# A change to a kernel

A Trainium2 kernel in raw Bass. Each change is traced through the code before it is run; then its result is given, and at the end why.

## The inputs

The reference program's inputs, by name, type and shape:

~~~text
x: float32 [8, 128, 512]
itok_B_0_15: int32 [8]
condB_coeff: float32 [8]
itok_B_3_7: int32 [8]
itok_B_0_2: int32 [8]
mask_Bx4096x4096_ik1: int32 [8, 512, 512]
L0_cond_W: float32 [512, 512]
L0_cond_lora_A: float32 [16, 512, 16]
L0_cond_lora_B: float32 [16, 16, 512]
L1_cond_W: float32 [512, 512]
L1_cond_b: float32 [512]
L2_cond_A: float32 [8, 512, 16]
L2_cond_B: float32 [8, 16, 512]
L3_cond_W: float32 [512, 512]
L3_cond_lora_A: float32 [5, 512, 32]
L3_cond_lora_B_w: float32 [512, 32]
~~~

## The kernel

This version passes the check below. Parts that the changes do not touch are left out, as marked.

~~~python
from contextlib import ExitStack
import concourse.bass as bass
from concourse import mybir
F32 = mybir.dt.float32
F32R = mybir.dt.float32r
I32 = mybir.dt.int32
ALU = mybir.AluOpType
ACT = mybir.ActivationFunctionType
def build(nc, x, idx0, coeff, idx2, idx3, mask, W0, A0, B0, W1, bias, A2, B2, W3, A3, Bw, out):
    P = 128
    NB, S, D = x.shape
    C = D // P
    PAIRS = NB // 2
    R0 = A0.shape[2]
    R2 = A2.shape[2]
    R3 = A3.shape[2]
    HALF = P // 2
    assert S == P and R0 == 16 and R2 == 16 and R3 == 32 and NB * R2 == P
    ctx = ExitStack()
    with ctx:
        def sb(name, shape, dt=F32):
            return ctx.enter_context(nc.sbuf_tensor(name, shape, dt))
        def ps(name, shape):
            return ctx.enter_context(nc.psum_tensor(name, shape, F32))
        def sem(name):
            return ctx.enter_context(nc.semaphore(name))
        def f32(ap):
            return ap.bitcast(F32)
        x_nat = sb("x_nat", [P, 2, 2, D])
        stage_a = sb("stage_a", [P, C, D])
        stage_b = sb("stage_b", [P, C, D])
        w0_hi, w0_lo = sb("w0_hi", [P, C, D], F32R), sb("w0_lo", [P, C, D], F32R)
        w1_t = sb("w1_t", [P, C, D])
        w3_hi, w3_lo = sb("w3_hi", [P, C, D], F32R), sb("w3_lo", [P, C, D], F32R)
        xt_hi, xt_lo = sb("xt_hi", [P, C, 2 * P], F32R), sb("xt_lo", [P, C, 2 * P], F32R)
        pair_a = sb("pair_a_hi", [P, C, 2 * P], F32R), sb("pair_a_lo", [P, C, 2 * P], F32R)
# ... lines 37 to 42 stand in the diff
        mix = sb("mix", [P, 2, C, D])
        m_hi, m_lo = sb("m_hi", [P, 2, C, D], F32R), sb("m_lo", [P, 2, C, D], F32R)
        a0 = sb("a0", [P, C, NB, R0])
        b2 = sb("b2", [P, D])
        a3 = sb("a3", [P, C, NB * R3])
        a0_st = sb("a0_st", [P, C, NB, 2, 2, R0], F32R)
        b0 = sb("b0", [P, D])
        b0_hi, b0_lo = sb("b0_hi", [P, 2, D], F32R), sb("b0_lo", [P, 2, D], F32R)
        xr = sb("xr", [P, 2 * P], F32R)
        xr_st = sb("xr_st", [P, 2 * P], F32R)
        a2_hi, a2_lo = sb("a2_hi", [P, C, P], F32R), sb("a2_lo", [P, C, P], F32R)
        d_hi, d_lo = sb("d_hi", [P, C, NB, HALF], F32R), sb("d_lo", [P, C, NB, HALF], F32R)
        uw_st = sb("uw_st", [P, 2, P], F32R)
        bw_t = sb("bw_t", [P, D])
        h_t = sb("h_t", [P, 2, P])
        same = sb("same", [P, 2, P])
        g_hl = sb("g_hl", [P, 2, D], F32R)
        up = sb("up", [P, 2, 2, D], F32R)
        ident = sb("ident", [P, P])
        bias_bc = sb("bias_bc", [P, D])
        c_bc = sb("c_bc", [P, NB])
        c_two = sb("c_two", [P, NB])
        c_neg = sb("c_neg", [P, NB])
        lo_row = sb("lo_row", [P, 1])
        idx_sb = sb("idx_sb", [1, 3, NB], I32)
        a2 = a0[:].rearrange("p c b r -> p c (b r)")
        bw_nat = x2_nat[:, 1, 0:C * R3].rearrange("p (q r) -> p q r", q=C)
        bw_rep = x2_nat[:, 0, :].rearrange("p (q n) -> p q n", q=C)
        p_tr = [ps(f"p_tr{i}", [P, D]) for i in range(2)]
        p_l0 = ps("p_l0", [P, C, 2 * P])
        p_l1 = ps("p_l1", [P, D])
        p_dn = ps("p_dn", [P, 2, 2 * P])
        p_out = [ps(f"p_out{i}", [P, D]) for i in range(2)]
        in_idx0, in_idx, bw_ok = sem("in_idx0"), sem("in_idx"), sem("bw_ok")
        in_small, in_bw = sem("in_small"), sem("in_bw")
        in_x = [sem(f"in_x{i}") for i in range(2)]
# ... lines 79 to 114 stand in the diff
            return sum(k in BOTH for k, _ in USES[:n + 1])
        block = ctx.enter_context(nc.Block())
        def sample_indices(engine, t, last):
            _, regs = nc.values_load_multi_w_load_instructions(
                idx_sb[0:1, t, :], engines=[engine], min_val=0, max_val=last)
            return regs
        @block.sync
        def _(sp):
            def load_x(p):
                if p >= 2:
                    sp.wait_ge(tr_full, use("x", 2 * (p - 2) + 1) + 1)
                sp.dma_start(x_nat[:, p % 2], x[2 * p:2 * p + 2].rearrange("b t d -> t b d")).then_inc(in_x[p % 2], 16)
            def load_mask(b):
                if b >= 2:
                    sp.wait_ge(ml_ok, 2 * (b - 1))
                sp.dma_start(mix[:, b % 2].bitcast(I32), mask[b].rearrange("(c p) o -> p c o", p=P)).then_inc(in_mask[b % 2], 16)
            sp.dma_start(idx_sb[0:1, 0, :], idx0.rearrange("(a n) -> a n", a=1)).then_inc(in_idx0, 16)
# ... lines 132 to 165 stand in the diff
            for i in range(C):
                sp.wait_ge(stored[i], 16 * len(range(i, NB - 2, C)))
            sp.wait_ge(stored_last, 32)
        @block.gpsimd
        def _(pool):
            pool.memset(ident[:], 0.0).then_inc(zero_ok, 1)
            pool.wait_ge(zero_ok, 1)
            pool.affine_select(out=ident[:], in_=ident[:], compare_op=ALU.not_equal, fill=1.0, base=0,
                               pattern=[[-1, P]], channel_multiplier=1).then_inc(ident_ok, 1)
            pool.wait_ge(in_idx0, 16)
            i0 = sample_indices(mybir.EngineType.Pool, 0, B0.shape[0] - 1)
            def load_b0(p):
                if p >= 1:
                    pool.wait_ge(b0l_ok, p)
                for s in range(2):
                    pool.dma_start(b0[s * HALF:(s + 1) * HALF],
                                   B0[bass.ds(i0[2 * p + s], 1)].to_broadcast([4, R0, D])).then_inc(in_b0, 16)
            load_b0(0)
            pool.memset(f32(xr_st[:]), 0.0).then_inc(const_ok, 1)
            pool.memset(lo_row[:], 0.0).then_inc(const_ok, 1)
            pool.wait_ge(const_ok, 2)
            for s in range(2):
                pool.memset(lo_row[s * HALF + 32:s * HALF + 64], -1.0).then_inc(const_ok, 1)
            pool.wait_ge(in_small, 32)
            pool.wait_ge(const_ok, 4)
            pool.tensor_scalar(c_two[:], c_bc[:], 2.0, None, ALU.mult).then_inc(const_ok, 1)
            pool.tensor_scalar(c_neg[:], c_bc[:], -1.0, None, ALU.mult).then_inc(const_ok, 1)
            load_b0(1)
# ... lines 194 to 199 stand in the diff
            pool.memset(f32(up[:]), 0.0).then_inc(zero_ok, 1)
            pool.wait_ge(zero_ok, 5)
            for step, side in enumerate((1, -1)):
                for g in range(2):
                    pool.affine_select(out=same[:, g, :].rearrange("p (b r) -> p b r", r=R2),
                                       in_=same[:, g, :].rearrange("p (b r) -> p b r", r=R2),
                                       compare_op=ALU.is_ge, fill=0.0,
                                       base=side * 4 * g * R3 + (R3 - 1 if side < 0 else 0),
                                       pattern=[[-side * R3, NB], [0, R2]],
# ... lines 209 to 211 left out
            def load_up(p):
                if p >= 1:
                    pool.wait_ge(out_full, 2 * p)
                for s in range(2):
                    b = 2 * p + s
                    for h in range(2):
                        pool.dma_start(f32(up[h * HALF:h * HALF + R2, s]),
                                       f32(g_hl[b * R2:(b + 1) * R2, :, :])).then_inc(in_up, 16)
            load_b0(2)
            pool.wait_ge(gl_ok, 1)
            load_up(0)
            load_b0(3)
            for p in range(1, PAIRS):
                load_up(p)
                for b in (2 * p - 2, 2 * p - 1):
                    pool.wait_ge(out_ok, b + 1)
# ... lines 228 to 238 stand in the diff
                n = use(kind, b)
                act.wait_ge(tr_full, n + 1)
                s = b % 2
                cp(dst[:, :, s * P:(s + 1) * P], p_tr[n % 2][:].rearrange("p (c t) -> p c t", c=C)).then_inc(tr_act, 1)
            def x1_high(p, h):
                act.wait_ge(l0_full, 2 * p + h + 1)
                cp(x1_of(p)[0][:, 2 * h:2 * h + 2, :], p_l0[:, 2 * h:2 * h + 2, :]).then_inc(x1h_ok, 1)
            def b0_high(p):
                act.wait_ge(in_b0, 32 * (p + 1))
# ... lines 248 to 271 stand in the diff
                rows = slice(s * HALF, (s + 1) * HALF)
# ... lines 273 to 373 stand in the diff
            out_copy(NB - 1)
        @block.vector
        def _(dve):
            def lo(o, full, hi):
                return nc.vector.tensor_tensor(o, full, f32(hi), ALU.subtract)
            def transposed_lo(kind, b, hi, dst):
                n = use(kind, b)
                dve.wait_ge(tr_act, n + 1)
                cols = slice((b % 2) * P, (b % 2 + 1) * P)
                lo(dst[:, :, cols], p_tr[n % 2][:].rearrange("p (c t) -> p c t", c=C), hi[:, :, cols]).then_inc(tr_dve, 1)
            def x1_low(p, h):
                dve.wait_ge(x1h_ok, 2 * p + h + 1)
                at = slice(2 * h, 2 * h + 2)
                hi, low = x1_of(p)
                lo(low[:, at], p_l0[:, at], hi[:, at]).then_inc(x1l_ok, 1)
            def b0_low(p):
                dve.wait_ge(b0h_ok, p + 1)
                lo(b0_lo[:, p % 2], b0[:], b0_hi[:, p % 2]).then_inc(b0l_ok, 1)
            def xr_stack(p):
                dve.wait_ge(xr_ok, p + 1)
                for s in range(2):
                    rows, cols = slice(s * HALF, (s + 1) * HALF), slice(s * P, (s + 1) * P)
# ... lines 396 to 413 stand in the diff
            def uw_low(b):
                s = b % 2
                dve.wait_ge(uwh_ok, b + 1)
                rows, other = slice(s * HALF, (s + 1) * HALF), slice((1 - s) * HALF, (2 - s) * HALF)
# ... lines 418 to 433 stand in the diff
                   p_tr[n % 2][:].rearrange("p (c b r) -> p (c b) r", c=C, r=R2),
                   d_hi[:, :, :, 0:R2].rearrange("p c b r -> p (c b) r")).then_inc(tr_dve, 1)
                dve.wait_ge(ht_full, 1)
# ... lines 437 to 495 stand in the diff
                    x2_bias(2 * p + 1)
                    xr_stack(p + 1)
                    m_low(2 * p + 2)
                    mix_weights(2 * p + 3)
# ... lines 500 to 506 stand in the diff
                    x2_bias(2 * p + 1)
                transposed_lo("x2", 2 * p, *x2_of(p))
                transposed_lo("x2", 2 * p + 1, *x2_of(p))
                if p + 2 < PAIRS:
# ... lines 511 to 518 stand in the diff
            uw_low(NB - 1)
        @block.tensor
        def _(pe):
            mm = nc.tensor.matmul
            def bank_free(n):
                if n >= 2:
                    pe.wait_ge(tr_act, n - 1)
                    if dve_reads(n - 2):
                        pe.wait_ge(tr_dve, dve_reads(n - 2))
            def transpose4(kind, i, blocks):
                n = use(kind, i)
                bank_free(n)
# ... lines 531 to 536 stand in the diff
            def transpose_x2(b):
                pe.wait_ge(x2_ok, b + 1)
                transpose4("x2", b, lambda c: x2_nat[:, b % 2, c * P:(c + 1) * P])
# ... lines 540 to 575 stand in the diff
                    pe.wait_ge(x2_ok, b)
                tok = slice((b % 2) * P, (b % 2 + 1) * P)
                x1_hi, x1_lo = x1_of(b // 2)
                for c in range(C):
                    if c % 2 == 0:
                        pe.wait_ge(ml_ok, 2 * b + c // 2 + 1)
                    mm(p_l1[:], x1_hi[:, c, tok], m_hi[:, b % 2, c], start=(c == 0), stop=False)
                    mm(p_l1[:], x1_hi[:, c, tok], m_lo[:, b % 2, c], start=False, stop=False)
                    t = mm(p_l1[:], x1_lo[:, c, tok], m_hi[:, b % 2, c], start=False, stop=(c == C - 1))
                t.then_inc(l1_full, 1)
            def down2(p):
                pe.wait_ge(tr_act, use("x2", 2 * p + 1) + 1)
                pe.wait_ge(tr_dve, dve_reads(use("x2", 2 * p + 1)))
                if p == 0:
                    pe.wait_ge(tr_dve, dve_reads(use("b2", 0)))
                    pe.wait_ge(adapt_l, 2)
                else:
                    pe.wait_ge(uwl_ok, 2 * p)
                pe.wait_ge(xrst_ok, 2 * min(p + 2, PAIRS))
                x2_hi, x2_lo = x2_of(p)
                for c in range(C):
                    wh = d_hi[:, c, 2 * p:2 * p + 2].rearrange("p b r -> p (b r)")
                    wl = d_lo[:, c, 2 * p:2 * p + 2].rearrange("p b r -> p (b r)")
                    mm(p_dn[:, 1], wh, x2_hi[:, c], start=(c == 0), stop=False)
                    mm(p_dn[:, 1], wh, x2_lo[:, c], start=False, stop=False)
                    t = mm(p_dn[:, 1], wl, x2_hi[:, c], start=False, stop=(c == C - 1))
                t.then_inc(dn2_full, 1)
            def layer23(b):
                s = b % 2
                tok = slice(s * P, (s + 1) * P)
# ... lines 606 to 612 stand in the diff
                for c in range(C):
                    mm(po[:], x2_hi[:, c, tok], w3_hi[:, c], start=(c == 0), stop=False)
                    mm(po[:], x2_hi[:, c, tok], w3_lo[:, c], start=False, stop=False)
                    mm(po[:], x2_lo[:, c, tok], w3_hi[:, c], start=False, stop=False)
# ... lines 617 to 623 stand in the diff
                pe.wait_ge(in_b2, 16 * NB)
                transpose4("b2", 0, lambda c: b2[:, c * P:(c + 1) * P])
                pe.wait_ge(in_a2, 16 * NB)
                pe.wait_ge(in_a3, 16 * NB)
                for g in range(2):
                    for k in range(C):
# ... lines 630 to 676 stand in the diff
                    layer23(2 * p - 1)
                if p + 2 < PAIRS:
                    transpose_x(2 * p + 4)
                    transpose_x(2 * p + 5)
                if p == 0:
                    adapters()
            down2(PAIRS - 1)
            layer23(NB - 2)
            layer23(NB - 1)
# ... lines 686 to 688 left out
def kernel(**inputs):
# ... lines 690 to 695 left out
    for name in _INS:
        a = _np.ascontiguousarray(inputs[name])
        arrays[f"in_{name}_dram"] = a
        args.append(nc.dram_tensor(f"in_{name}_dram", a.shape, _mybir.dt.from_np(a.dtype), kind="ExternalInput").ap())
    shape = inputs["x"].shape
    args.append(nc.dram_tensor("out_0_dram", shape, _mybir.dt.float32, kind="ExternalOutput").ap())
# ... lines 702 to 704 left out
~~~

## The check

Each version is built for the chip and then run in the instruction-level simulator with its race detector on. The run must end, and the outputs must be finite and agree with the reference within bounds. A version can fail by a data race, a semaphore race, a deadlock, NaN or inf, wrong values, a read of memory that it has not written, or a refusal by the build. The simulator fills memory that was never written with NaN and refuses most reads of bytes that still belong to an earlier tile.

## Change 1, to the kernel above

~~~diff
--- before.py
+++ after.py
@@ -37,6 +37,10 @@
         pair_b = sb("pair_b_hi", [P, C, 2 * P], F32R), sb("pair_b_lo", [P, C, 2 * P], F32R)
         def x1_of(p):
             return pair_b if p == 0 else pair_a
+        def xt_of(p):
+            if p == 1:
+                return m_hi[:, 1, :, 0:2 * P], m_lo[:, 1, :, 0:2 * P]
+            return xt_hi[:], xt_lo[:]
         def x2_of(p):
             return pair_a if p == PAIRS - 1 else pair_b
         x2_nat = sb("x2_nat", [P, 2, D])
@@ -79,36 +83,34 @@
         in_w0 = [sem(f"in_w0{c}") for c in range(C)]
         in_w1, in_w3 = sem("in_w1"), sem("in_w3")
         in_mask = [sem(f"in_mask{i}") for i in range(2)]
-        in_a0 = sem("in_a0")
+        in_a0_first, in_a0 = sem("in_a0_first"), sem("in_a0")
         in_b0 = sem("in_b0")
-        in_a2, in_b2, in_a3, in_up = sem("in_a2"), sem("in_b2"), sem("in_a3"), sem("in_up")
+        in_a2, in_b2, in_a3, in_up, in_upc = (sem(n) for n in ("in_a2", "in_b2", "in_a3", "in_up", "in_upc"))
         stored = [sem(f"stored{i}") for i in range(C)]
         stored_last = sem("stored_last")
         ident_ok, const_ok, zero_ok, fill_ok = sem("ident_ok"), sem("const_ok"), sem("zero_ok"), sem("fill_ok")
-        w0_diag, w1_diag, w3_diag = sem("w0_diag"), sem("w1_diag"), sem("w3_diag")
-        w0h_ok, w0l_ok, w3h_ok, w3l_ok = sem("w0h_ok"), sem("w0l_ok"), sem("w3h_ok"), sem("w3l_ok")
+        w0_diag, w0h_ok, w0l_ok = sem("w0_diag"), sem("w0h_ok"), sem("w0l_ok")
         tr_full, tr_act, tr_dve = sem("tr_full"), sem("tr_act"), sem("tr_dve")
         a0h_ok, a0l_ok = sem("a0h_ok"), sem("a0l_ok")
         b0h_ok, b0l_ok = sem("b0h_ok"), sem("b0l_ok")
         dn0_full, xr_ok, xrst_ok = sem("dn0_full"), sem("xr_ok"), sem("xrst_ok")
         l0_full, x1h_ok, x1l_ok = sem("l0_full"), sem("x1h_ok"), sem("x1l_ok")
-        sign_ok, mix_ok, mh_ok, ml_ok = sem("sign_ok"), sem("mix_ok"), sem("mh_ok"), sem("ml_ok")
+        mix_ok, mh_ok, ml_ok = sem("mix_ok"), sem("mh_ok"), sem("ml_ok")
         l1_full, x2_ok = sem("l1_full"), sem("x2_ok")
         dn2_full, uwh_ok, uwl_ok = sem("dn2_full"), sem("uwh_ok"), sem("uwl_ok")
         out_full, out_ok = sem("out_full"), sem("out_ok")
         adapt_h, adapt_l = sem("adapt_h"), sem("adapt_l")
         ht_full, ht_ok, g_full, gh_ok, gl_ok = (sem(n) for n in ("ht_full", "ht_ok", "g_full", "gh_ok", "gl_ok"))
         upc_h, upc_l = sem("upc_h"), sem("upc_l")
-        USES = [("x", 0), ("x", 1)] + [("w1", c) for c in range(C)] + [("bw", 0), ("x", 2), ("x", 3)]
+        USES = [("x", b) for b in range(4)] + [("w1", c) for c in range(C)]
+        USES += [("w3", c) for c in range(C)] + [("bw", 0)]
         for p in range(PAIRS):
-            if p == 0:
-                USES += [("w3", c) for c in range(C)]
             USES += [("x2", 2 * p), ("x2", 2 * p + 1)]
             if p + 2 < PAIRS:
                 USES += [("x", 2 * p + 4), ("x", 2 * p + 5)]
             if p == 0:
                 USES += [("b2", 0)]
-        BOTH = ("x", "x2", "b2")
+        BOTH = ("x", "x2", "b2", "w3")
         def use(kind, i):
             return USES.index((kind, i))
         def dve_reads(n):
@@ -132,34 +134,30 @@
             load_x(0)
             for c in range(C):
                 sp.dma_start(stage_a[:, c], W0[c * P:(c + 1) * P]).then_inc(in_w0[c], 16)
-            sp.dma_start(stage_b[:], W1.rearrange("(q p) i -> p q i", p=P)).then_inc(in_w1, 16)
+            load_x(1)
             sp.wait_ge(in_idx0, 16)
             i0 = sample_indices(mybir.EngineType.SP, 0, A0.shape[0] - 1)
             for b in range(NB):
-                sp.dma_start(a0[:, :, b, :], A0[bass.ds(i0[b], 1)].rearrange("a (c p) r -> p (a c) r", p=P)).then_inc(in_a0, 16)
+                sp.dma_start(a0[:, :, b, :], A0[bass.ds(i0[b], 1)].rearrange("a (c p) r -> p (a c) r", p=P)).then_inc(
+                    in_a0_first if b < 2 else in_a0, 16)
+            sp.dma_start(stage_b[:], W1.rearrange("(q p) i -> p q i", p=P)).then_inc(in_w1, 16)
             load_mask(0)
-            load_x(1)
             load_mask(1)
             sp.wait_ge(w0l_ok, C)
             sp.dma_start(stage_a[:], W3.rearrange("(q p) i -> p q i", p=P)).then_inc(in_w3, 16)
             sp.wait_ge(in_idx, 32)
             i2 = sample_indices(mybir.EngineType.SP, 1, A2.shape[0] - 1)
-            i3 = sample_indices(mybir.EngineType.SP, 2, A3.shape[0] - 1)
             for b in range(NB):
                 sp.dma_start(b2[b * R2:(b + 1) * R2, :], B2[bass.ds(i2[b], 1)].rearrange("a r i -> (a r) i")).then_inc(in_b2, 16)
-            for b in range(NB):
-                sp.dma_start(a3[:, :, b * R3:(b + 1) * R3], A3[bass.ds(i3[b], 1)].rearrange("a (k p) r -> p (a k) r", p=P)).then_inc(in_a3, 16)
             load_mask(2)
-            sp.wait_ge(a0l_ok, 2)
+            sp.wait_ge(a0l_ok, 4)
             for b in range(NB):
                 sp.dma_start(a2[:, :, b * R2:(b + 1) * R2], A2[bass.ds(i2[b], 1)].rearrange("a (k p) r -> p (a k) r", p=P)).then_inc(in_a2, 16)
+            load_x(2)
             load_mask(3)
-            for p in range(PAIRS):
-                if p + 2 < PAIRS:
-                    load_x(p + 2)
-                if p + 2 < PAIRS:
-                    load_mask(2 * p + 4)
-                    load_mask(2 * p + 5)
+            load_x(3)
+            for b in range(4, NB):
+                load_mask(b)
             for b in (NB - 2, NB - 1):
                 sp.wait_ge(out_ok, b + 1)
                 sp.dma_start(out[b], stage_b[:, b % C]).then_inc(stored_last, 16)
@@ -194,6 +192,10 @@
             pool.wait_ge(in_bw, 16)
             for k in range(4):
                 pool.tensor_copy(bw_rep[:, :, k * R3:(k + 1) * R3], bw_nat).then_inc(bw_ok, 1)
+            pool.wait_ge(in_idx, 32)
+            i3 = sample_indices(mybir.EngineType.Pool, 2, A3.shape[0] - 1)
+            for b in range(NB):
+                pool.dma_start(a3[:, :, b * R3:(b + 1) * R3], A3[bass.ds(i3[b], 1)].rearrange("a (k p) r -> p (a k) r", p=P)).then_inc(in_a3, 16)
             pool.memset(same[:], 1.0).then_inc(zero_ok, 1)
             pool.memset(f32(d_hi[:]), 0.0).then_inc(zero_ok, 1)
             pool.memset(f32(d_lo[:]), 0.0).then_inc(zero_ok, 1)
@@ -228,11 +230,6 @@
                     pool.dma_start(out[b], stage_b[:, b % C]).then_inc(stored[b % C], 16)
         @block.scalar
         def _(act):
-            for i, t in ((1, idx2), (2, idx3)):
-                act.dma_start(idx_sb[0:1, i, :], t.rearrange("(a n) -> a n", a=1)).then_inc(in_idx, 16)
-            act.dma_start(c_bc[:], coeff.rearrange("(a n) -> a n", a=1).to_broadcast([P, NB])).then_inc(in_small, 16)
-            act.dma_start(bias_bc[:], bias.rearrange("(a n) -> a n", a=1).to_broadcast([P, D])).then_inc(in_small, 16)
-            act.dma_start(bw_nat, Bw.rearrange("(q p) r -> p q r", p=P)).then_inc(in_bw, 16)
             def cp(o, i, **kw):
                 return nc.scalar.activation(o, i, ACT.Copy, **kw)
             def transposed_hi(kind, b, dst):
@@ -248,24 +245,24 @@
                 if p >= 2:
                     act.wait_ge(l0_full, 2 * (p - 1))
                 cp(b0_hi[:, p % 2], b0[:]).then_inc(b0h_ok, 1)
+            def a0_high(b, n):
+                for rep in range(2):
+                    cp(a0_st[:, :, b:b + n, rep, 0, :], a0[:, :, b:b + n, :]).then_inc(a0h_ok, 1)
             def xr_high(p):
                 act.wait_ge(dn0_full, p + 1)
                 if p >= 1:
                     act.wait_ge(xrst_ok, 2 * p)
                 cp(xr[:], p_dn[:, 0]).then_inc(xr_ok, 1)
-            def sign_times_c(b):
-                act.wait_ge(in_mask[b % 2], 16 * (b // 2 + 1))
-                for h in range(2):
-                    at = mix[:, b % 2, 2 * h:2 * h + 2]
-                    nc.scalar.activation(at, at.bitcast(I32), ACT.Identity,
-                                         scale=c_two[:, b:b + 1], bias=c_neg[:, b:b + 1]).then_inc(sign_ok, 1)
             def m_high(b, halves=(0, 1)):
                 for h in halves:
                     act.wait_ge(mix_ok, 2 * b + h + 1)
+                    if b == 1:
+                        act.wait_ge(l0_full, 4)
                     if b >= 2:
                         act.wait_ge(l1_full, b - 1)
                     at = slice(2 * h, 2 * h + 2)
-                    cp(m_hi[:, b % 2, at], mix[:, b % 2, at]).then_inc(mh_ok, 1)
+                    nc.scalar.activation(m_hi[:, b % 2, at], mix[:, b % 2, at], ACT.Identity,
+                                         bias=c_neg[:, b:b + 1]).then_inc(mh_ok, 1)
             def uw_high(b):
                 s = b % 2
                 act.wait_ge(dn2_full, b // 2 + 1)
@@ -273,101 +270,100 @@
                 cp(uw_st[rows, s, :], p_dn[rows, 1, s * P:(s + 1) * P]).then_inc(uwh_ok, 1)
             def out_copy(b):
                 act.wait_ge(out_full, b + 1)
-                if b == 0:
-                    act.wait_ge(w3l_ok, 1)
                 if b >= C:
                     act.wait_ge(stored[b % C], 16 * (b // C))
                 cp(stage_b[:, b % C], p_out[b % 2][:]).then_inc(out_ok, 1)
             def adapters_high():
-                act.wait_ge(in_a2, 16 * NB)
-                cp(a2_hi[:], a2).then_inc(adapt_h, 1)
                 act.wait_ge(in_a3, 16 * NB)
                 act.wait_ge(zero_ok, 5)
                 cp(d_hi[:, :, :, 32:64].rearrange("p c b r -> p (c b) r"),
                    a3[:].rearrange("p c (b r) -> p (c b) r", r=R3)).then_inc(adapt_h, 1)
-                for h in range(2):
-                    rows = slice(h * HALF + 32, h * HALF + 64)
-                    for s in range(2):
-                        cp(up[rows, s, 0], bw_t[rows, :]).then_inc(upc_h, 1)
+                act.wait_ge(in_a2, 16 * NB)
+                cp(a2_hi[:], a2).then_inc(adapt_h, 1)
                 n = use("b2", 0)
                 act.wait_ge(tr_full, n + 1)
                 cp(d_hi[:, :, :, 0:R2].rearrange("p c b r -> p (c b) r"),
                    p_tr[n % 2][:].rearrange("p (c b r) -> p (c b) r", c=C, r=R2)).then_inc(tr_act, 1)
+            def g_high():
                 act.wait_ge(g_full, 1)
                 cp(g_hl[:, 0], p_out[0][:]).then_inc(gh_ok, 1)
-            transposed_hi("x", 0, xt_hi)
-            transposed_hi("x", 1, xt_hi)
+            def weights_out(kind, c, dst):
+                n = use(kind, c)
+                act.wait_ge(tr_full, n + 1)
+                cp(dst[:, c], p_tr[n % 2][:]).then_inc(tr_act, 1)
+            transposed_hi("x", 0, xt_of(0)[0])
+            act.dma_start(c_bc[:], coeff.rearrange("(a n) -> a n", a=1).to_broadcast([P, NB])).then_inc(in_small, 16)
+            transposed_hi("x", 1, xt_of(0)[0])
+            for i, t in ((1, idx2), (2, idx3)):
+                act.dma_start(idx_sb[0:1, i, :], t.rearrange("(a n) -> a n", a=1)).then_inc(in_idx, 16)
             for c in range(C):
                 act.wait_ge(w0_diag, c + 1)
                 cp(w0_hi[:, c], stage_a[:, c]).then_inc(w0h_ok, 1)
+            act.wait_ge(in_a0_first, 32)
+            a0_high(0, 2)
+            transposed_hi("x", 2, xt_of(1)[0])
             b0_high(0)
-            act.wait_ge(in_a0, 16 * NB)
-            for rep in range(2):
-                cp(a0_st[:, :, :, rep, 0, :].rearrange("p c b r -> p (c b) r"),
-                   a0[:].rearrange("p c b r -> p (c b) r")).then_inc(a0h_ok, 1)
-            for c in range(C):
-                n = use("w1", c)
-                act.wait_ge(tr_full, n + 1)
-                cp(w1_t[:, c], p_tr[n % 2][:]).then_inc(tr_act, 1)
+            transposed_hi("x", 3, xt_of(1)[0])
             xr_high(0)
+            act.dma_start(bw_nat, Bw.rearrange("(q p) r -> p q r", p=P)).then_inc(in_bw, 16)
+            act.dma_start(bias_bc[:], bias.rearrange("(a n) -> a n", a=1).to_broadcast([P, D])).then_inc(in_small, 16)
+            act.wait_ge(in_a0, 16 * (NB - 2))
+            a0_high(2, NB - 2)
+            x1_high(0, 0)
+            weights_out("w1", 0, w1_t)
+            weights_out("w1", 1, w1_t)
+            x1_high(0, 1)
+            weights_out("w1", 2, w1_t)
+            weights_out("w1", 3, w1_t)
+            b0_high(1)
+            xr_high(1)
+            act.wait_ge(const_ok, 6)
+            m_high(0)
+            x1_high(1, 0)
+            x1_high(1, 1)
+            for c in range(2):
+                weights_out("w3", c, w3_hi)
+            m_high(1)
+            for c in range(2, C):
+                weights_out("w3", c, w3_hi)
             act.wait_ge(tr_full, use("bw", 0) + 1)
             cp(bw_t[:], p_tr[use("bw", 0) % 2][:], scale=0.5).then_inc(tr_act, 1)
-            act.wait_ge(const_ok, 6)
-            sign_times_c(0)
-            x1_high(0, 0)
-            b0_high(1)
-            m_high(0)
-            x1_high(0, 1)
-            transposed_hi("x", 2, xt_hi)
-            transposed_hi("x", 3, xt_hi)
-            xr_high(1)
-            sign_times_c(1)
-            x1_high(1, 0)
-            m_high(1)
-            x1_high(1, 1)
             for p in range(PAIRS):
                 last = p == PAIRS - 1
-                if p == 0:
-                    for c in range(C):
-                        n = use("w3", c)
-                        act.wait_ge(tr_full, n + 1)
-                        cp(stage_b[:, c], p_tr[n % 2][:]).then_inc(tr_act, 1)
-                    sign_times_c(2)
-                    act.wait_ge(w3_diag, C)
-                    cp(w3_hi[:], stage_b[:]).then_inc(w3h_ok, 1)
-                elif not last:
+                if 1 <= p and not last:
                     b0_high(p + 1)
-                    sign_times_c(2 * p + 2)
+                    if p == 1:
+                        g_high()
                     uw_high(2 * p - 2)
                     uw_high(2 * p - 1)
                     m_high(2 * p + 2)
                     xr_high(p + 1)
-                    sign_times_c(2 * p + 3)
                     m_high(2 * p + 3)
                     x1_high(p + 1, 0)
                     x1_high(p + 1, 1)
-                else:
+                elif last:
                     uw_high(2 * p - 2)
                     uw_high(2 * p - 1)
                 if p >= 1:
                     out_copy(2 * p - 2)
-                if p >= 1 and not last:
+                    if not last:
+                        out_copy(2 * p - 1)
+                transposed_hi("x2", 2 * p, x2_of(p)[0])
+                transposed_hi("x2", 2 * p + 1, x2_of(p)[0])
+                if last:
                     out_copy(2 * p - 1)
-                if last:
-                    transposed_hi("x2", 2 * p, x2_of(p)[0])
-                    transposed_hi("x2", 2 * p + 1, x2_of(p)[0])
-                    out_copy(2 * p - 1)
-                else:
-                    transposed_hi("x2", 2 * p, x2_of(p)[0])
-                    transposed_hi("x2", 2 * p + 1, x2_of(p)[0])
                 if p + 2 < PAIRS:
                     transposed_hi("x", 2 * p + 4, xt_hi)
                     transposed_hi("x", 2 * p + 5, xt_hi)
                 if p == 0:
+                    m_high(2)
                     adapters_high()
-                    m_high(2)
-                    sign_times_c(3)
+                    rows = slice(32, 64)
+                    cp(up[rows, 0, 0], bw_t[rows, :]).then_inc(upc_h, 1)
                     m_high(3)
+                    act.wait_ge(upc_l, 1)
+                    for h, s in ((0, 1), (1, 0), (1, 1)):
+                        act.dma_start(f32(up[h * HALF + 32:h * HALF + 64, s]), f32(up[rows, 0])).then_inc(in_upc, 16)
             uw_high(NB - 2)
             uw_high(NB - 1)
             out_copy(NB - 2)
@@ -396,18 +392,17 @@
                     nc.vector.scalar_tensor_tensor(xr_st[rows, cols], f32(xr[rows, cols]), lo_row[rows, 0:1],
                                                    p_dn[rows, 0, cols], ALU.mult, ALU.add).then_inc(xrst_ok, 1)
             def mix_weights(b):
+                dve.wait_ge(in_mask[b % 2], 16 * (b // 2 + 1))
                 for h in range(2):
-                    dve.wait_ge(sign_ok, 2 * b + h + 1)
                     at = slice(2 * h, 2 * h + 2)
-                    nc.vector.tensor_tensor(mix[:, b % 2, at], mix[:, b % 2, at], w1_t[:, at], ALU.add).then_inc(mix_ok, 1)
+                    nc.vector.scalar_tensor_tensor(mix[:, b % 2, at], mix[:, b % 2, at].bitcast(I32), c_two[:, b:b + 1],
+                                                   w1_t[:, at], ALU.mult, ALU.add).then_inc(mix_ok, 1)
             def m_low(b, halves=(0, 1)):
                 for h in halves:
                     dve.wait_ge(mh_ok, 2 * b + h + 1)
                     at = slice(2 * h, 2 * h + 2)
-                    lo(m_lo[:, b % 2, at], mix[:, b % 2, at], m_hi[:, b % 2, at]).then_inc(ml_ok, 1)
-            def add_identity(t, c, done):
-                at = t[:, c, c * P:(c + 1) * P]
-                nc.vector.tensor_tensor(at, at, ident[:], ALU.add).then_inc(done, 1)
+                    nc.vector.scalar_tensor_tensor(m_lo[:, b % 2, at], mix[:, b % 2, at], c_neg[:, b:b + 1],
+                                                   f32(m_hi[:, b % 2, at]), ALU.add, ALU.subtract).then_inc(ml_ok, 1)
             def x2_bias(b):
                 dve.wait_ge(l1_full, b + 1)
                 nc.vector.tensor_tensor(x2_nat[:, b % 2], p_l1[:], bias_bc[:], ALU.add).then_inc(x2_ok, 1)
@@ -418,16 +413,11 @@
                 lo(uw_st[other, s, :], p_dn[rows, 1, s * P:(s + 1) * P], uw_st[rows, s, :]).then_inc(uwl_ok, 1)
             def adapters_low():
                 dve.wait_ge(adapt_h, 1)
-                lo(a2_lo[:], a2, a2_hi[:]).then_inc(adapt_l, 1)
-                dve.wait_ge(adapt_h, 2)
                 lo(d_lo[:, :, :, 32:64].rearrange("p c b r -> p (c b) r"),
                    a3[:].rearrange("p c (b r) -> p (c b) r", r=R3),
                    d_hi[:, :, :, 32:64].rearrange("p c b r -> p (c b) r")).then_inc(adapt_l, 1)
-                for h in range(2):
-                    rows = slice(h * HALF + 32, h * HALF + 64)
-                    for s in range(2):
-                        dve.wait_ge(upc_h, 2 * h + s + 1)
-                        lo(up[rows, s, 1], bw_t[rows, :], up[rows, s, 0]).then_inc(upc_l, 1)
+                dve.wait_ge(adapt_h, 2)
+                lo(a2_lo[:], a2, a2_hi[:]).then_inc(adapt_l, 1)
                 n = use("b2", 0)
                 dve.wait_ge(tr_act, n + 1)
                 lo(d_lo[:, :, :, 0:R2].rearrange("p c b r -> p (c b) r"),
@@ -437,59 +427,69 @@
                 dve.wait_ge(fill_ok, 4)
                 nc.vector.tensor_tensor(h_t[:].rearrange("p g n -> p (g n)"), p_out[1][:, 0:2 * P],
                                         same[:].rearrange("p g n -> p (g n)"), ALU.mult).then_inc(ht_ok, 1)
+            def g_low():
                 dve.wait_ge(gh_ok, 1)
                 lo(g_hl[:, 1], p_out[0][:], g_hl[:, 0]).then_inc(gl_ok, 1)
+            def w3_low(c):
+                n = use("w3", c)
+                dve.wait_ge(tr_act, n + 1)
+                lo(w3_lo[:, c], p_tr[n % 2][:], w3_hi[:, c]).then_inc(tr_dve, 1)
+            def w0_identity(c):
+                dve.wait_ge(in_w0[c], 16)
+                at = stage_a[:, c, c * P:(c + 1) * P]
+                nc.vector.tensor_tensor(at, at, ident[:], ALU.add).then_inc(w0_diag, 1)
             def w0_low(c):
                 dve.wait_ge(w0h_ok, c + 1)
                 lo(w0_lo[:, c], stage_a[:, c], w0_hi[:, c]).then_inc(w0l_ok, 1)
+            def a0_low(b, n, done):
+                for rep in range(2):
+                    dve.wait_ge(a0h_ok, done + rep + 1)
+                    lo(a0_st[:, :, b:b + n, rep, 1, :], a0[:, :, b:b + n, :],
+                       a0_st[:, :, b:b + n, rep, 0, :]).then_inc(a0l_ok, 1)
             dve.wait_ge(ident_ok, 1)
-            transposed_lo("x", 0, xt_hi, xt_lo)
-            transposed_lo("x", 1, xt_hi, xt_lo)
-            for c in range(C):
-                dve.wait_ge(in_w0[c], 16)
-                add_identity(stage_a, c, w0_diag)
-                if c >= 1:
-                    w0_low(c - 1)
-            w0_low(C - 1)
+            transposed_lo("x", 0, *xt_of(0))
+            transposed_lo("x", 1, *xt_of(0))
+            w0_identity(0)
+            w0_identity(1)
+            w0_low(0)
+            w0_identity(2)
+            w0_low(1)
+            w0_identity(3)
+            w0_low(2)
+            w0_low(3)
+            a0_low(0, 2, 0)
+            transposed_lo("x", 2, *xt_of(1))
             b0_low(0)
-            for rep in range(2):
-                dve.wait_ge(a0h_ok, rep + 1)
-                lo(a0_st[:, :, :, rep, 1, :].rearrange("p c b r -> p (c b) r"),
-                   a0[:].rearrange("p c b r -> p (c b) r"),
-                   a0_st[:, :, :, rep, 0, :].rearrange("p c b r -> p (c b) r")).then_inc(a0l_ok, 1)
-            for c in range(C):
-                dve.wait_ge(tr_act, use("w1", c) + 1)
-                add_identity(w1_t, c, w1_diag)
+            transposed_lo("x", 3, *xt_of(1))
             dve.wait_ge(const_ok, 4)
             xr_stack(0)
-            dve.wait_ge(w1_diag, C)
+            a0_low(2, NB - 2, 2)
+            x1_low(0, 0)
+            x1_low(0, 1)
+            b0_low(1)
+            xr_stack(1)
+            dve.wait_ge(tr_act, use("w1", C - 1) + 1)
+            dve.wait_ge(const_ok, 6)
             mix_weights(0)
-            x1_low(0, 0)
-            b0_low(1)
             m_low(0)
-            x1_low(0, 1)
-            transposed_lo("x", 2, xt_hi, xt_lo)
-            transposed_lo("x", 3, xt_hi, xt_lo)
-            xr_stack(1)
+            x1_low(1, 0)
+            x1_low(1, 1)
             mix_weights(1)
-            x1_low(1, 0)
+            dve.wait_ge(in_small, 32)
+            for c in range(2):
+                w3_low(c)
             m_low(1)
-            x1_low(1, 1)
-            dve.wait_ge(in_small, 32)
+            x2_bias(0)
+            for c in range(2, C):
+                w3_low(c)
+            x2_bias(1)
             for p in range(PAIRS):
                 last = p == PAIRS - 1
-                if p == 0:
-                    x2_bias(0)
-                    x2_bias(1)
-                    mix_weights(2)
-                    for c in range(C):
-                        dve.wait_ge(tr_act, use("w3", c) + 1)
-                        add_identity(stage_b, c, w3_diag)
-                    dve.wait_ge(w3h_ok, 1)
-                    lo(w3_lo[:], stage_b[:], w3_hi[:]).then_inc(w3l_ok, 1)
-                elif not last:
+                if 1 <= p and not last:
                     b0_low(p + 1)
                     x2_bias(2 * p)
+                    if p == 1:
+                        g_low()
                     mix_weights(2 * p + 2)
                     uw_low(2 * p - 2)
                     uw_low(2 * p - 1)
@@ -500,7 +500,7 @@
                     m_low(2 * p + 3)
                     x1_low(p + 1, 0)
                     x1_low(p + 1, 1)
-                else:
+                elif last:
                     x2_bias(2 * p)
                     uw_low(2 * p - 2)
                     uw_low(2 * p - 1)
@@ -511,8 +511,11 @@
                     transposed_lo("x", 2 * p + 4, xt_hi, xt_lo)
                     transposed_lo("x", 2 * p + 5, xt_hi, xt_lo)
                 if p == 0:
+                    mix_weights(2)
+                    m_low(2)
                     adapters_low()
-                    m_low(2)
+                    dve.wait_ge(upc_h, 1)
+                    lo(up[32:64, 0, 1], bw_t[32:64, :], up[32:64, 0, 0]).then_inc(upc_l, 1)
                     mix_weights(3)
                     m_low(3)
             uw_low(NB - 2)
@@ -531,6 +534,13 @@
                 for c in range(C):
                     t = nc.tensor.transpose(p_tr[n % 2][:, c * P:(c + 1) * P], blocks(c), ident[:])
                 t.then_inc(tr_full, 1)
+            def transpose_weights(kind, i, src):
+                n = use(kind, i)
+                bank_free(n)
+                for c in range(C):
+                    nc.tensor.transpose(p_tr[n % 2][:, c * P:(c + 1) * P], src[:, c, i * P:(i + 1) * P], ident[:])
+                mm(p_tr[n % 2][:, i * P:(i + 1) * P], ident[:], ident[:], start=False, stop=True,
+                   skip_group_check=True).then_inc(tr_full, 1)
             def transpose_x(b):
                 pe.wait_ge(in_x[b // 2 % 2], 16 * (b // 4 + 1))
                 transpose4("x", b, lambda c: x_nat[:, b // 2 % 2, b % 2, c * P:(c + 1) * P])
@@ -540,36 +550,40 @@
             def down0(p):
                 pe.wait_ge(tr_act, use("x", 2 * p + 1) + 1)
                 pe.wait_ge(tr_dve, dve_reads(use("x", 2 * p + 1)))
-                if p == 0:
-                    pe.wait_ge(a0l_ok, 2)
-                else:
+                pe.wait_ge(a0l_ok, 2 if p == 0 else 4)
+                if p >= 1:
                     pe.wait_ge(xrst_ok, 2 * p)
                 if p >= 2:
                     pe.wait_ge(uwl_ok, 2 * (p - 1))
                 for c in range(C):
                     w = a0_st[:, c, 2 * p:2 * p + 2].rearrange("p b e h r -> p (b e h r)")
-                    mm(p_dn[:, 0], w, xt_hi[:, c], start=(c == 0), stop=False)
-                    t = mm(p_dn[:, 0], w, xt_lo[:, c], start=False, stop=(c == C - 1))
+                    mm(p_dn[:, 0], w, xt_of(p)[0][:, c], start=(c == 0), stop=False)
+                    t = mm(p_dn[:, 0], w, xt_of(p)[1][:, c], start=False, stop=(c == C - 1))
                 t.then_inc(dn0_full, 1)
-            def layer0(p, between=lambda: None):
-                if p >= 1:
-                    pe.wait_ge(x1l_ok, 2 * p)
+            def layer0_main(p, q):
+                if p >= 1 and q % 2 == 0:
+                    pe.wait_ge(x1l_ok, 2 * (p - 1) + q // 2 + 1)
+                x_hi, x_lo = xt_of(p)
+                o = slice(q * P, (q + 1) * P)
+                for c in range(C):
+                    if p == 0 and q == 0:
+                        pe.wait_ge(w0l_ok, c + 1)
+                    mm(p_l0[:, q], w0_hi[:, c, o], x_hi[:, c], start=(c == 0), stop=False)
+                    mm(p_l0[:, q], w0_hi[:, c, o], x_lo[:, c], start=False, stop=False)
+                    mm(p_l0[:, q], w0_lo[:, c, o], x_hi[:, c], start=False, stop=False)
+            def layer0_side(p, q):
+                if q == 0:
+                    pe.wait_ge(xrst_ok, 2 * p + 2)
+                    pe.wait_ge(b0l_ok, p + 1)
+                o = slice(q * P, (q + 1) * P)
+                mm(p_l0[:, q], b0_hi[:, p % 2, o], xr_st[:], start=False, stop=False)
+                t = mm(p_l0[:, q], b0_lo[:, p % 2, o], xr_st[:], start=False, stop=True)
+                if q % 2:
+                    t.then_inc(l0_full, 1)
+            def layer0(p):
                 for q in range(C):
-                    o = slice(q * P, (q + 1) * P)
-                    for c in range(C):
-                        if p == 0 and q == 0:
-                            pe.wait_ge(w0l_ok, c + 1)
-                        mm(p_l0[:, q], w0_hi[:, c, o], xt_hi[:, c], start=(c == 0), stop=False)
-                        mm(p_l0[:, q], w0_hi[:, c, o], xt_lo[:, c], start=False, stop=False)
-                        mm(p_l0[:, q], w0_lo[:, c, o], xt_hi[:, c], start=False, stop=False)
-                    if q == 0:
-                        between()
-                        pe.wait_ge(xrst_ok, 2 * p + 2)
-                        pe.wait_ge(b0l_ok, p + 1)
-                    mm(p_l0[:, q], b0_hi[:, p % 2, o], xr_st[:], start=False, stop=False)
-                    t = mm(p_l0[:, q], b0_lo[:, p % 2, o], xr_st[:], start=False, stop=True)
-                    if q % 2:
-                        t.then_inc(l0_full, 1)
+                    layer0_main(p, q)
+                    layer0_side(p, q)
             def layer1(b):
                 pe.wait_ge(x1l_ok, 2 * (b // 2) + 2)
                 if b >= 1:
@@ -606,7 +620,7 @@
                 po = p_out[b % 2]
                 x2_hi, x2_lo = x2_of(b // 2)
                 if b == 0:
-                    pe.wait_ge(w3l_ok, 1)
+                    pe.wait_ge(tr_dve, dve_reads(use("w3", C - 1)))
                     pe.wait_ge(gl_ok, 1)
                 if b >= 2:
                     pe.wait_ge(out_ok, b - 1)
@@ -617,7 +631,7 @@
                 pe.wait_ge(uwl_ok, b + 1)
                 pe.wait_ge(in_up, 64 * (b // 2 + 1))
                 if b == 0:
-                    pe.wait_ge(upc_l, 4)
+                    pe.wait_ge(in_upc, 48)
                 mm(po[:], uw_st[:, s], up[:, s, 0], start=False, stop=False)
                 mm(po[:], uw_st[:, s], up[:, s, 1], start=False, stop=True).then_inc(out_full, 1)
             def adapters():
@@ -630,47 +644,68 @@
                         t = mm(p_out[1][:, g * P:(g + 1) * P], a3[:, k, g * P:(g + 1) * P], a2[:, k, :],
                                start=(k == 0), stop=(k == C - 1))
                 t.then_inc(ht_full, 1)
-                pe.wait_ge(adapt_l, 1)
-                pe.wait_ge(w3l_ok, 1)
+            def up_projection():
+                pe.wait_ge(adapt_l, 2)
+                pe.wait_ge(tr_dve, dve_reads(use("w3", C - 1)))
                 for k in range(C):
                     mm(p_out[0][:], a2_hi[:, k], w3_hi[:, k], start=(k == 0), stop=False)
                     mm(p_out[0][:], a2_hi[:, k], w3_lo[:, k], start=False, stop=False)
                     mm(p_out[0][:], a2_lo[:, k], w3_hi[:, k], start=False, stop=False)
                 pe.wait_ge(ht_ok, 1)
+                pe.wait_ge(tr_act, use("bw", 0) + 1)
                 for g in range(2):
                     t = mm(p_out[0][:], h_t[:, g], bw_t[:], start=False, stop=(g == 1))
                 t.then_inc(g_full, 1)
             pe.wait_ge(ident_ok, 1)
             transpose_x(0)
             transpose_x(1)
-            def first_side_path():
-                pe.wait_ge(in_w1, 16)
-                for i in range(C):
-                    transpose4("w1", i, lambda q: stage_b[:, q, i * P:(i + 1) * P])
-                down0(0)
-                pe.wait_ge(bw_ok, 4)
-                transpose4("bw", 0, lambda c: bw_rep[:, c, :])
-            layer0(0, first_side_path)
+            layer0_main(0, 0)
+            layer0_main(0, 2)
             transpose_x(2)
             transpose_x(3)
+            down0(0)
+            layer0_side(0, 0)
+            layer0_main(0, 1)
+            layer0_side(0, 1)
+            layer0_side(0, 2)
+            layer0_main(0, 3)
+            layer0_side(0, 3)
+            pe.wait_ge(in_w1, 16)
+            transpose_weights("w1", 0, stage_b)
+            transpose_weights("w1", 1, stage_b)
             down0(1)
-            layer0(1)
+            layer0_main(1, 0)
+            layer0_side(1, 0)
+            transpose_weights("w1", 2, stage_b)
+            layer0_main(1, 1)
+            layer0_side(1, 1)
+            transpose_weights("w1", 3, stage_b)
+            for q in (2, 3):
+                layer0_main(1, q)
+                layer0_side(1, q)
             for p in range(PAIRS):
+                if p == 0:
+                    pe.wait_ge(in_w3, 16)
+                    transpose_weights("w3", 0, stage_a)
+                    transpose_weights("w3", 1, stage_a)
                 layer1(2 * p)
+                if p == 0:
+                    transpose_weights("w3", 2, stage_a)
+                    transpose_weights("w3", 3, stage_a)
+                    pe.wait_ge(bw_ok, 4)
+                    transpose4("bw", 0, lambda c: bw_rep[:, c, :])
+                if p == 1:
+                    up_projection()
                 if p >= 1:
                     down2(p - 1)
                 layer1(2 * p + 1)
-                if p == 0:
-                    pe.wait_ge(in_w3, 16)
-                    for i in range(C):
-                        transpose4("w3", i, lambda q: stage_a[:, q, i * P:(i + 1) * P])
-                elif p + 1 < PAIRS:
+                if p >= 1 and p + 1 < PAIRS:
                     down0(p + 1)
                     layer0(p + 1)
                 if p >= 1:
                     layer23(2 * p - 2)
-                if p >= 1 and p + 1 < PAIRS:
-                    layer23(2 * p - 1)
+                    if p + 1 < PAIRS:
+                        layer23(2 * p - 1)
                 transpose_x2(2 * p)
                 transpose_x2(2 * p + 1)
                 if p == PAIRS - 1:
~~~

### Trace

1. The hunks in order.
- `xt_of(p)`: pair 1 uses `m_hi[:, 1, :, 0:2 * P]` and the `m_lo` counterpart.
- Semaphores: adds `in_a0_first` and `in_upc`; drops `w1_diag`, `w3_diag`, `w3h_ok`, `w3l_ok`, `sign_ok`. `USES` is reordered and `w3` joins `BOTH`.
- SP: new load order; the A3 loads move to Pool after the `bw_rep` copies.
- ACT: DMAs are issued later, `a0_high` is split, `sign_times_c` goes, `w3_hi` comes straight from PSUM, and `up` is copied by DMA.
- DVE: fused `mix_weights` and `m_low`; `w3_low`, `w0_identity` and `a0_low`; `x2_bias(0)` and `x2_bias(1)` are placed before the loop.
- PE: `transpose_weights` adds the identity by matmul, `layer0` is split, the `bw` transpose moves behind `layer1(0)`, and `up_projection` moves to p=1.

2. Shapes: NB=8 and PAIRS=4. `p_tr` of [P, D] fp32 with four P-wide blocks gives C=4, D=512, one bank. `p_l0` takes two banks, q 0,1 and q 2,3.

3. `USES` numbers: x0..x3 = 0..3, w1 = 4..7, w3 = 8..11, bw = 12, x2 0,1 = 13,14, x4,5 = 15,16, b2 = 17. PE issues them in that order. ACT's `tr_act` order agrees, and so does DVE's `tr_dve` order: x0..x3, w3 0..3, x2 0,1, x4,5, b2.

4. Is the pair 1 alias of `m_hi[:, 1]` safe? `m_high(1)` waits `l0_full` 4, reached after `layer0(1)`, and `down0(1)` comes earlier on PE. `m_low(1)` waits `mh_ok` 3 and 4, so it follows. DVE's read of the high part in x3 precedes `down0(1)` through `tr_dve` 4. `act.wait_ge(l0_full, 4)` covers it.

5. Do the split `layer0` groups break in a shared bank? main(0,0) opens the first bank and main(0,2) the second. side(0,0) ends before main(0,1) starts, and side(0,2) ends before main(0,3). No group is open when its bank's bits are cleared. For p=1, q=0 waits `x1l_ok` 1 and q=2 waits 2, each covering the bank it rewrites. main(0,0) has no `tr_dve` wait, but `w0l_ok` 1 comes from `w0_low(0)`, behind both `transposed_lo` calls on DVE.

6. A0: the first two loads give `in_a0_first` 32 and the other six give `in_a0` 96. `a0l_ok` reaches 2, then 4. `down0` waits 2 for p=0 and 4 otherwise, and SP reloads `a2` over `a0` only after 4.

7. The sign arithmetic: mix = 2c·mask + W; high rounds mix − c; low is (mix − c) − high. That equals the earlier sum. `load_mask(b)` waits `ml_ok` 2(b−1), after both readers. The in-place DVE operation has SBUF operands only. `const_ok` 6 is waited on by ACT and DVE before `c_neg` and `c_two` are used.

8. `up`: rows 32:64 of side 0 are written by ACT and DVE, and the DMAs wait `upc_l` 1. The zero fill precedes through `zero_ok` 5. PE waits `in_upc` 48 = 3·16. This agrees.

9. `transpose_weights` issues four transposes into one bank, then `mm(..., ident[:], ident[:], start=False)` on block i. Which bits are set by then? The Trainium skill's PSUM page says a matmul with `first_mm` clears the bits of the whole 2 KiB bank, and that an fp32 transpose sets bits on its outputs. If each transpose carries the start flag, transpose c=3 leaves only block 3 set. For i=0,1,2 the identity matmul would then overwrite W's diagonal block instead of adding. The flag of `nc.tensor.transpose` is not printed, so this stays a likely fault that gives finite wrong values, seen only at the final comparison.

10. The moved `bw` transpose. `bw_rep = x2_nat[:, 0, :]` and `bw_nat = x2_nat[:, 1, 0:C * R3]`. Pool writes `bw_rep` with four `tensor_copy(...).then_inc(bw_ok, 1)`. `x2_bias(b)` writes `x2_nat[:, b % 2]`. Formerly PE waited `bw_ok` 4 and transposed inside `first_side_path`, before any `layer1`. Now PE runs w3 0, w3 1, `layer1(0)`, w3 2, w3 3, and only then `pe.wait_ge(bw_ok, 4)` and the transpose.

11. What orders `x2_bias(0)`? DVE waits `l1_full` 1, incremented by `layer1(0)`, ahead of the `bw_ok` wait on PE. Does PE at least read `bw_rep` first? `bank_free(12)` waits `tr_act` 11 and `tr_dve >= dve_reads(10)`; USES[:11] holds x0..x3 and w3 0,1,2, which is 7. Seven needs `w3_low(2)`, and on DVE that follows `x2_bias(0)`. So the transpose always reads `x2_nat[:, 0]` after the bias write. `bw_t` is then built from layer 1's output, which is finite but wrong. This read is ordered against the write.

12. Are Pool's copies ordered against `x2_bias(0)`? Both write `x2_nat[:, 0]`. Pool's increments at or after the copies are `bw_ok`, `in_a3`, `zero_ok` 2..5, `fill_ok`, later `in_b0`, the `up` loads and `stored`. DVE's waits up to `x2_bias(0)`: `ident_ok`, `tr_act`, `in_w0`, `w0h_ok`, `a0h_ok`, `b0h_ok` 1,2, `const_ok` 4,6, `xr_ok`, `x1h_ok`, `in_mask`, `mh_ok`, `in_small`, `l1_full` 1. `const_ok` 6 precedes the copies on Pool, and `b0h_ok` 2 needs only `load_b0(1)`, issued before them.

13. Through ACT: up to w3 1 and `m_high(1)` it waits on `in_a0_first` 32, `in_a0` 96, `in_b0` 64, `const_ok` 6 and values from PE and DVE; it issues the `bw_nat` DMA but never waits `in_bw` or `bw_ok`. Through PE: `layer1(0)` waits `x1l_ok`, `ml_ok` and transposes, none after the copies. Through SP: `in_w3` comes after `w0l_ok` 4. No chain exists, so the two writes of `x2_nat[:, 0]` are unordered. Timing would usually place the copies first, but nothing enforces it.

14. Half 1: `x2_bias(1)` waits `l1_full` 2, from `layer1(1)`, after PE's `bw_ok` wait. Pool's reads of `bw_nat` are therefore ordered before that write. Only half 0 is exposed.

15. Remaining places. Does `stage_b` take outputs too early? `out_full` 1 comes long after the w1 transposes. W3 enters `stage_a` after `w0l_ok` 4. `layer23(0)` waits `gl_ok` before rewriting `p_out[0]`, and `up_projection` waits `ht_ok` before `p_out[1]` is reused. In p=1, `layer1(2)`, `up_projection`, `g_high` and `g_low`, then `load_up(0)`, make no cycle.

16. Weighing: no deadlock, refusal or unwritten read was found. Two faults give finite wrong values at the end, one of them certain (`bw_t` read after the overwrite). The unordered Pool and DVE writes of `x2_nat[:, 0]` would be met earlier, when `x2_bias(0)` runs under the race detector. The forecast is a data race there, with wrong values as the alternative should the detector not report it.

Verdict before the run: it fails with a data race (chance of passing: 4 in 100).

### Result

The version deadlocked.

~~~text
DeadlockException: Deadlock detected!
simulate(): machine quiescent with 11 timeline(s) still parked — deadlock:
  Core 0: ACT waits for PE, PE waits for DVE, DVE waits for ACT.
  Core 0: ACT is stuck at I-662 (Activation, kernel.py:234): tr_full (Sem135) is 6 and must be >= 7. PE I-1183 (Matmult, kernel.py:542) would add 1, but comes 8 instructions after I-1174, where PE is stuck; 19 more instructions would add to it.
  Core 0: PE is stuck at I-1174 (EventSemaphore, just before kernel.py:579): xrst_ok (Sem144) is 2 and must be >= 4. DVE I-873 (TensorScalarPtr, kernel.py:392) would add 1, but comes 1 instruction after I-871, where DVE is stuck; 5 more instructions would add to it.
  Core 0: DVE is stuck at I-871 (TensorTensor, kernel.py:374): b0h_ok (Sem140) is 1 and must be >= 2. ACT I-666 (Activation, kernel.py:234) would add 1, but comes 2 instructions after I-662, where ACT is stuck; 2 more instructions would add to it.
  Core 0: SP is stuck at I-293 (DMACopy, kernel.py:132): ml_ok (Sem150) is 0 and must be >= 2. DVE I-881 (TensorScal
~~~

## Trying a fix

The message shows a cycle; its SP line is cut. ACT sits in `weights_out("w1", 2, w1_t)`, wanting `tr_full` 7. PE reaches that transpose only after `layer0_side(1, 0)`, which wants `xrst_ok` 4. DVE adds it in `xr_stack(1)`, behind `b0_low(1)`, stuck on `b0h_ok` 2. ACT adds that in `b0_high(1)`, placed after w1 3. The new interleaving of w1 on ACT and PE set it off. ACT must supply `b0_high(1)` and `xr_high(1)` before w1 2; moving them keeps PE's overlap. Two hidden faults are mended too: bw is transposed after `x2_bias(0)` overwrote it, so it goes before w3 in `USES`, PE and ACT; the identity matmul likely overwrites the diagonal, so that block comes last, as one matmul group.

~~~diff
--- before.py
+++ after.py
@@ -104,5 +104,5 @@
         upc_h, upc_l = sem("upc_h"), sem("upc_l")
         USES = [("x", b) for b in range(4)] + [("w1", c) for c in range(C)]
-        USES += [("w3", c) for c in range(C)] + [("bw", 0)]
+        USES += [("bw", 0)] + [("w3", c) for c in range(C)]
         for p in range(PAIRS):
             USES += [("x2", 2 * p), ("x2", 2 * p + 1)]
@@ -314,12 +314,14 @@
             weights_out("w1", 1, w1_t)
             x1_high(0, 1)
+            b0_high(1)
+            xr_high(1)
             weights_out("w1", 2, w1_t)
             weights_out("w1", 3, w1_t)
-            b0_high(1)
-            xr_high(1)
             act.wait_ge(const_ok, 6)
             m_high(0)
             x1_high(1, 0)
             x1_high(1, 1)
+            act.wait_ge(tr_full, use("bw", 0) + 1)
+            cp(bw_t[:], p_tr[use("bw", 0) % 2][:], scale=0.5).then_inc(tr_act, 1)
             for c in range(2):
                 weights_out("w3", c, w3_hi)
@@ -327,6 +329,4 @@
             for c in range(2, C):
                 weights_out("w3", c, w3_hi)
-            act.wait_ge(tr_full, use("bw", 0) + 1)
-            cp(bw_t[:], p_tr[use("bw", 0) % 2][:], scale=0.5).then_inc(tr_act, 1)
             for p in range(PAIRS):
                 last = p == PAIRS - 1
@@ -539,5 +539,8 @@
                 bank_free(n)
                 for c in range(C):
-                    nc.tensor.transpose(p_tr[n % 2][:, c * P:(c + 1) * P], src[:, c, i * P:(i + 1) * P], ident[:])
+                    if c != i:
+                        nc.tensor.transpose(p_tr[n % 2][:, c * P:(c + 1) * P], src[:, c, i * P:(i + 1) * P], ident[:])
+                mm(p_tr[n % 2][:, i * P:(i + 1) * P], src[:, i, i * P:(i + 1) * P], ident[:], start=True, stop=False,
+                   skip_group_check=True)
                 mm(p_tr[n % 2][:, i * P:(i + 1) * P], ident[:], ident[:], start=False, stop=True,
                    skip_group_check=True).then_inc(tr_full, 1)
@@ -686,4 +689,6 @@
             for p in range(PAIRS):
                 if p == 0:
+                    pe.wait_ge(bw_ok, 4)
+                    transpose4("bw", 0, lambda c: bw_rep[:, c, :])
                     pe.wait_ge(in_w3, 16)
                     transpose_weights("w3", 0, stage_a)
@@ -693,6 +698,4 @@
                     transpose_weights("w3", 2, stage_a)
                     transpose_weights("w3", 3, stage_a)
-                    pe.wait_ge(bw_ok, 4)
-                    transpose4("bw", 0, lambda c: bw_rep[:, c, :])
                 if p == 1:
                     up_projection()
~~~

`b0_high(1)` and `xr_high(1)` need only `load_b0(1)`, `down0(1)` and `xr_stack(0)`, none behind w1 2, so the cycle opens. With bw as use 8 and w3 as 9 to 12, PE and ACT orders still match, and `bw_ok` 4 before `layer1(0)` orders Pool's copies and the transpose before `x2_bias(0)`. The diagonal group sets its bits itself. Risks are matmul rounding on the diagonal and a race in parts never reached; a pass is likelier than not. Chance of passing: 77 in 100.

The patched version passed the check.

The run confirms that the cycle is gone; the patched version was not run on a chip. "ACT must supply" is too strong: PE could also run w1 2 and w1 3 before `layer0_side(1, 0)`. The patch cures the deadlock and gives up placing the `bw` transpose behind `layer1(0)`: PE now waits for Pool's `bw_rep` copies first. No run tested the `bw` hunks or the diagonal hunk alone, so no run shows that either is needed.

## Why change 1 failed

The deciding rule comes from the code and the message: each engine takes its waits in program order. The Trainium skill's PSUM page calls the ScalarE and VectorE queues strict FIFO, and its TensorE page keeps matmuls in program order, so a chip would hang too (not run). Before the change `first_side_path` issued all four w1 transposes inside `layer0(0)`, so nothing of pair 1 on PE stood ahead of them.

The trace in hindsight. Step 3 is true as far as it goes but stopped too soon. It said "ACT's `tr_act` order agrees" and compared the sequence of transposes, not the other waits between them. Step 5 checked `x1l_ok` for pair 1 but skipped `pe.wait_ge(xrst_ok, 2 * p + 2)` in `layer0_side`. Step 13 then assumed that ACT passes w1 2 and reaches `m_high(1)`, and step 16 claimed that no deadlock was found. Step 15 had looked for a cycle at p=1 of the main loop, not in the code ahead of it.

The `bw` overwrite and the unordered writes of `x2_nat[:, 0]` in steps 10 to 13 lie past the stall, so the failing run could not show them. By the printed lines the reasoning about these two faults is sound. The patched version closes both by placing `bw_ok` 4 and the transpose ahead of `layer1(0)`. In the patched version the diagonal block no longer depends on the answer to the flag question of step 9.

To carry over. When work is interleaved anew on several engines, take each wait at its first trips, find the increment that meets it, and list what its engine must pass first. Matching the order of one semaphore's uses does not rule out a cycle through the others.
